# A change to a kernel

A Trainium2 kernel in raw Bass. Each change is traced through the code before it is run; then its result is given, and at the end why.

## The inputs

The reference program's inputs, by name, type and shape:

~~~text
L0_attn_x: float32 [2, 2048, 128]
L0_attn_w_q: float32 [128, 1024]
L0_attn_w_k: float32 [128, 1024]
L0_attn_w_v: float32 [128, 2048]
L0_attn_w_a: float32 [128, 16]
L0_attn_w_b: float32 [128, 16]
L0_attn_w_g: float32 [128, 2048]
L0_attn_w_out: float32 [2048, 128]
L0_attn_A_log: float32 [16]
L0_attn_dt_bias: float32 [16]
L0_attn_conv_q: float32 [1024, 4]
L0_attn_conv_k: float32 [1024, 4]
L0_attn_conv_v: float32 [2048, 4]
L0_attn_norm_w: float32 [128]
L0_ffn_wqkv: float32 [2, 128, 1536]
L0_ffn_q_scale: float32 [2, 64]
L0_ffn_k_scale: float32 [2, 64]
L0_ffn_wo: float32 [2, 512, 128]
L0_ffn_ln_g: float32 [2, 128]
L0_ffn_ln_b: float32 [2, 128]
L0_ffn_w1: float32 [2, 128, 682]
L0_ffn_b1: float32 [2, 682]
L0_ffn_w2: float32 [2, 341, 128]
L0_ffn_b2: float32 [2, 128]
L1_attn_time_maa_x: float32 [128]
L1_attn_time_maa: float32 [4, 1, 1, 128]
L1_attn_maa_w1: float32 [128, 128]
L1_attn_maa_w2: float32 [4, 32, 128]
L1_attn_decay_w1: float32 [64, 128]
L1_attn_decay_w2: float32 [64, 128]
L1_attn_aaa_w1: float32 [16, 128]
L1_attn_aaa_w2: float32 [16, 128]
L1_attn_kkk_w1: float32 [16, 128]
L1_attn_kkk_w2: float32 [16, 128]
L1_attn_gate_w1: float32 [128, 128]
L1_attn_gate_w2: float32 [128, 128]
L1_attn_ma_w1: float32 [16, 128]
L1_attn_ma_w2: float32 [16, 128]
L1_attn_mk_w1: float32 [16, 128]
L1_attn_mk_w2: float32 [16, 128]
L1_attn_time_decay: float32 [128]
L1_attn_time_faaaa: float32 [128]
L1_attn_time_aaaaa: float32 [128]
L1_attn_time_misc_a: float32 [128]
L1_attn_time_misc_k: float32 [128]
L1_attn_Wr: float32 [128, 128]
L1_attn_Wk: float32 [128, 128]
L1_attn_Wv: float32 [128, 128]
L1_attn_Wo: float32 [128, 128]
L1_attn_ln_w: float32 [128]
L1_attn_ln_b: float32 [128]
L1_ffn_wqkv: float32 [2, 128, 1536]
L1_ffn_q_scale: float32 [2, 64]
L1_ffn_k_scale: float32 [2, 64]
L1_ffn_wo: float32 [2, 512, 128]
L1_ffn_ln_g: float32 [2, 128]
L1_ffn_ln_b: float32 [2, 128]
L1_ffn_w1: float32 [2, 128, 682]
L1_ffn_b1: float32 [2, 682]
L1_ffn_w2: float32 [2, 341, 128]
L1_ffn_b2: float32 [2, 128]
~~~

## The kernel

This version passes the check below. Parts that the changes do not touch are left out, as marked.

~~~python
from contextlib import ExitStack, contextmanager
import numpy as np
import concourse.bass as bass
from concourse import mybir
F32 = mybir.dt.float32
ALU = mybir.AluOpType
ACT = mybir.ActivationFunctionType
AX_X = mybir.AxisListType.X
P = 128
B, T, D = 2, 2048, 128
NC = T // P
HALF = P // 2
# ... lines 13 to 32 left out
        cols = np.array([c for c in i if (c // s) % 2 == 0])
# ... lines 34 to 39 left out
    def __init__(self, sem, per, primed=False):
        self.sem, self.per, self.primed = sem, per, primed
    def prime(self, eng):
        assert self.primed
        eng.sem_inc(self.sem, self.per)
    def now(self, turn, k=None):
        k = self.per - 1 if k is None else k
        return self.sem, turn * self.per + (self.per * self.primed + k + 1)
    def before(self, turn, k=None):
# ... lines 49 to 67 left out
        self.eng, self.sem, self.per, self.k, self.turn = eng, sem, per, 0, 0
# ... lines 69 to 84 left out
        ps = ctx.enter_context(nc.psum_tensor("ps_xT", [P, 8, 4, P], F32))
# ... lines 86 to 110 left out
def gated_delta(nc, A, cst, xT, x1T, sems):
    names = ["w_q", "w_k", "w_v", "w_a", "w_b", "w_g", "w_out", "A_log", "dt_bias", "conv_q", "conv_k", "conv_v", "norm_w"]
    W = {n: A["L0_attn_" + n] for n in names}
    with ExitStack() as ctx:
        def sb(name, shape):
            return ctx.enter_context(nc.sbuf_tensor("gd_" + name, shape, F32))
# ... lines 117 to 123 left out
        S = sb("S", [P, H // 2, DV])
        mhalf = sb("mhalf", [P, 2 * H])
        ps = [ctx.enter_context(nc.psum_tensor(f"gd_ps{i}", [P, 512], F32)) for i in range(8)]
# ... lines 127 to 170 left out
        qk = sb("qk", [P, 2 * H, DK])
        v = sb("v", [P, H, DV])
        gate = sb("gate", [P, H, DV])
        qT = sb("qT", [P, H // 2, P])
        kT = sb("kT", [P, H // 2, P])
# ... lines 176 to 179 left out
        X = sb("X", [P, H, P])
# ... lines 181 to 193 left out
        Tm, o, R = gV, decay, v
        PT, yT, y, squares = scratch, X, delta, X
# ... lines 196 to 202 left out
        def sig(name, per, primed=False):
            return Signal(sems("gd_" + name), per, primed)
# ... lines 205 to 211 left out
        t_mm, t_out = sig("qk_turned", 4), sig("qkT", 4)
# ... lines 213 to 233 left out
        SLICE = [2, 3, 0, 1, 4, 5, 6, 7]
# ... lines 235 to 238 left out
        def half(gi):
            return slice(64 * (gi % 2), 64 * (gi % 2) + 64)
# ... lines 241 to 251 left out
        with nc.Block() as block:
# ... lines 253 to 270 left out
            def _(pe):
                w = lambda pair_: pe.wait_ge(*pair_)
                ident = cst[:, C_IDENT:C_IDENT + P]
                def project(n, i):
                    if 2 <= i < 4 or i >= 6:
                        w(proj_out.now(n, i - 2))
                    elif i >= 4:
                        w(t_out.now(n, i - 2))
                    for t in range(TAPS if i < 8 else 1):
                        ins = pe.matmul(ps[4 + i % 2][:], xwin[:, t:t + P] if i < 8 else xwin[:, PAD:PAD + P],
                                        taps[:, t, 512 * SLICE[i]:512 * (SLICE[i] + 1)] if i < 8 else w_g[:, 512 * (i - 8):512 * (i - 7)],
                                        start=(t == 0), stop=(t == TAPS - 1 or i >= 8))
                    ins.then_inc(proj_mm.sem, 1)
# ... lines 284 to 288 left out
                def mid(n):
# ... lines 290 to 295 left out
                    for part, normed in ((1, kn_s), (0, qn_s)):
# ... lines 297 to 304 left out
                        for g0 in range(0, G, 2):
                            w(t_out.now(n, 2 * (1 - part) + g0 // 2))
                            w(exp_s.now(n, g0 + 1) if part else nA_s.now(n, g0 + 1))
                            for k in range(HG):
                                for gi in (g0, g0 + 1):
                                    at = pair(HG * gi + k)
# ... lines 311 to 317 left out
                def late(n, b):
# ... lines 319 to 321 left out
                    for g0 in range(0, G, 2):
                        w(PT_s.now(n, g0 + 1)); w(S_s.before(n, g0 + 1))
                        for k in range(HG):
                            for gi in (g0, g0 + 1):
                                at = pair(HG * gi + k)
# ... lines 327 to 329 left out
                    for g0 in range(0, G, 2):
# ... lines 331 to 334 left out
                        for k in range(HG):
                            for gi in (g0, g0 + 1):
                                at = pair(HG * gi + k)
# ... lines 338 to 409 left out
            def _(act):
                yT_s.prime(act)
                w = lambda pair_: act.wait_ge(*pair_)
                def project(n, i):
                    w(proj_mm.now(n, i))
                    src = ps[4 + i % 2][:]
                    if i < 4:
                        dst = qk[:, 8 * SLICE[i]:8 * (SLICE[i] + 1)].rearrange("p (k two) x -> p two k x", two=2)
                        src = src.rearrange("p (two k x) -> p two k x", two=2, k=4)
                    else:
                        dst = (v[:, 4 * (i - 4):4 * (i - 3)] if i < 8 else gate[:, 4 * (i - 8):4 * (i - 7)]).rearrange("p h x -> p (h x)")
                    act.activation(dst, src, ACT.Silu).then_inc(proj_out.sem, 1)
# ... lines 422 to 426 left out
                def mid(n):
# ... lines 428 to 432 left out
                    for q in range(4):
                        w(t_mm.now(n, q))
                        dst = (kT if q < 2 else qT)[:, 4 * (q % 2):4 * (q % 2) + 4]
# ... lines 436 to 477 left out
            def _(dve):
# ... lines 479 to 488 left out
                def decays(n):
                    w(e_ab_s.now(n))
                    a, t0, t1, t2, t3 = e_ab[:, 0:H], *(t[:] for t in tmp[:4])
# ... lines 492 to 508 left out
                def norms(n):
                    cn.start(n)
                    for i, first in enumerate((H, 0)):
                        w(sq_s.now(n, i))
                        part = slice(first, first + H)
                        cn.link(dve.tensor_reduce(sq_sum[:, part], scratch[:].rearrange("p h (two x) -> p (h two) x", two=2)[:, part], AX_X, ALU.add))
                        if first:
                            dve.tensor_scalar(sq_sum[:, part], sq_sum[:, part], 1e-6, None, ALU.add).then_inc(ss_s.sem, 1)
                        else:
                            dve.tensor_scalar(sq_sum[:, part], sq_sum[:, part], 1e-6, float(DK), ALU.add, ALU.mult).then_inc(ss_s.sem, 1)
                    cn.end()
                    for i, (first, done) in enumerate(((H, kn_s), (0, qn_s))):
                        w(rn_s.now(n, i))
                        part = slice(first, first + H)
                        dve.tensor_tensor(qk[:, part], qk[:, part], r_norm[:, part].unsqueeze(2).to_broadcast([P, H, DK]), ALU.mult).then_inc(done.sem, 1)
# ... lines 524 to 552 left out
                def late(n):
# ... lines 554 to 560 left out
                    for l, s in enumerate(LEVELS):
                        for gi in range(G):
                            w(z_mm.now(n, G * l + gi))
                            mask = cst[:, C_MERGE + 64 * l:C_MERGE + 64 * (l + 1)].unsqueeze(1).to_broadcast([P, HG, 64])
# ... lines 565 to 620 left out
            def _(pool):
# ... lines 622 to 624 left out
                def early(n):
# ... lines 626 to 630 left out
                    for gi in range(G):
                        pool.tensor_tensor(heads(gV, gi), heads(g, gi).unsqueeze(2).to_broadcast([P, HG, P]),
                                           cst[:, C_UPTO:C_UPTO + P].unsqueeze(1).to_broadcast([P, HG, P]), ALU.mult).then_inc(gV_s.sem, 1)
                    for i, first in enumerate((H, 0)):
                        w(ss_s.now(n, i))
                        pool.tensor_tensor(r_norm[:, first:first + H], sq_sum[:, first:first + H], mhalf[:, 0:H], ALU.pow).then_inc(rn_s.sem, 1)
                def mid(n):
                    for gi in range(G):
                        w(exp_s.now(n, gi))
                        pool.tensor_tensor(heads(decay, gi), heads(decay, gi),
                                           cst[:, C_UPTO:C_UPTO + P].unsqueeze(1).to_broadcast([P, HG, P]), ALU.mult).then_inc(dec_s.sem, 1)
                    pool.memset(Tm[:], 0.0).then_inc(Tm_zero.sem, 1)
                def late(n):
                    w(t_mm.now(n)); w(dec_s.now(n))
                    for gi in range(G):
                        pool.tensor_tensor(k_dec(gi), of_group(gi, 1),
                                           heads(decay, gi)[:, :, P - 1:P].to_broadcast([P, HG, DK]), ALU.mult).then_inc(kd_s.sem, 1)
                    w(proj_out.now(n))
                    pool.tensor_tensor(gate[:], gate[:], norm_w[:].unsqueeze(1).to_broadcast([P, H, DV]), ALU.mult).then_inc(gate_s.sem, 1)
                def root(n):
                    for i in range(2):
                        w(oss_s.now(n, i))
                        part = slice(H // 2 * i, H // 2 * (i + 1))
                        pool.tensor_tensor(o_rn[:, part], tmp[4][:, part], mhalf[:, part], ALU.pow).then_inc(orn_s.sem, 1)
# ... lines 655 to 667 left out
AH, AD, WIN = 8, 64, 64
INNER = AH * AD
KEYS = WIN + P
# ... lines 671 to 674 left out
def rope_table():
    f = np.float32
    half = np.arange(0, AD, 2, dtype=f)
    inv = f(1.0) / np.power(f(10000.0), half / f(AD)).astype(f)
    t = np.arange(T, dtype=f)
    fr = (t[:, None] * inv[None, :]).astype(f)
    fr = np.concatenate([fr, fr], -1)
    base = (half + f(0.4 * AD)) / f(1.4 * AD)
    power = (t - f(T // 2)) / f(32.0)
    sc = np.power(base[None, :].astype(np.float64), power[:, None].astype(np.float64))
    sc = np.concatenate([sc, sc], -1)
    cos, sin = np.cos(fr.astype(np.float64)), np.sin(fr.astype(np.float64))
    sin = sin * np.where(np.arange(AD) < AD // 2, -1.0, 1.0)
    return np.stack([cos * sc * 8, sin * sc * 8, cos / sc, sin / sc], 1).astype(f)
def mask_table():
    p = np.arange(P)[:, None]
    i, j = p % WIN, np.arange(P)[None, :] - WIN
    seen = (j <= i) & (j >= i - WIN)
    return np.where(np.stack([seen & ((j >= 0) | (p >= WIN)), seen], 1), 0.0, NEG).astype(np.float32)
class LocalAttention:
    def __init__(self, nc, sems):
        def sig(name, per, primed=False):
# ... lines 697 to 711 stand in the diff
            return Signal(sems("ff_" + name), per, primed)
        self.f_loaded = sems("ff_loaded")
        self.f_h = sigf("h", 2)
        self.f_mean, self.f_xc, self.f_sq, self.f_var = sigf("mean_mm", 2), sigf("centred", 2), sigf("squares", 2), sigf("var_mm", 2)
        self.f_sd, self.f_rs, self.f_spread = sigf("variance", 2), sigf("rstd", 2), sigf("rstd_spread", 2)
        self.f_n, self.f_hn = sigf("scaled", 2), sigf("h_norm", 2)
        self.f_g_mm, self.f_a_mm, self.f_gelu, self.f_h2 = sigf("g_mm", 6), sigf("a_mm", 6, True), sigf("gelu", 6), sigf("hidden", 6)
        self.f_out, self.f_xo = sigf("out_mm", 2), sigf("x_out", 2, True)
        self.f_const = sems("ff_constants")
    def prime(self, nc):
# ... lines 722 to 735 stand in the diff
                self.f_xo.prime(dve)
def ffn_block(nc, A, cst, pre, xo, xa, sems):
    la = LocalAttention(nc, sems)
    la.prime(nc)
    W = {n: A[pre + n] for n in ("wqkv", "q_scale", "k_scale", "wo", "ln_g", "ln_b", "w1", "b1", "w2", "b2")}
    with ExitStack() as ctx:
        def sb(name, shape):
            return ctx.enter_context(nc.sbuf_tensor(pre + "sb_" + name, shape, F32))
        masks = sb("masks", [P, NC, P])
        rope = sb("rope", [P, NC, 4, AD])
        scales = sb("scales", [P, 4, AD])
        wqkv = sb("wqkv", [P, 3 * INNER])
        wo = sb("wo", [P, INNER // P, D])
        w1 = sb("w1", [P, 2 * HID])
        w2 = sb("w2", [P, 3, D])
        vecs = sb("vecs", [P, 9])
        ps = [ctx.enter_context(nc.psum_tensor(f"{pre}ps{i}", [P, 512], F32)) for i in range(8)]
        L = [ps[0:4], ps[4:8]]
        with nc.Block() as block:
# ... lines 755 to 758 left out
            def _(pool):
                pool.wait_ge(la.f_const, 16)
                pool.tensor_copy(masks[:, 2:NC], masks[:, 1:2].to_broadcast([P, NC - 2, P]))
        with nc.Fori(0, DEPTH) as layer:
            one = bass.ds(layer, 1)
            with nc.Block() as block:
                @block.sync
                def _(sp):
                    sp.dma_start(rope[:].rearrange("p c f d -> p c (f d)"), A["rope"].rearrange("(c p) f d -> p c (f d)", p=P)).then_inc(la.loaded, 16)
                    for i, n in enumerate(("q_scale", "k_scale")):
# ... lines 769 to 772 left out
                    sp.dma_start(wqkv[:], W["wqkv"][one].rearrange("o p n -> p (o n)")).then_inc(la.f_loaded, 16)
                    sp.dma_start(wo[:], W["wo"][one].rearrange("o (c p) n -> p (o c) n", p=P)).then_inc(la.f_loaded, 16)
# ... lines 775 to 779 left out
                    for i in range(2):
                        for k, (lo, hi) in enumerate(HID_CUTS):
                            sp.dma_start(vecs[0:hi - lo, 3 + 3 * i + k:4 + 3 * i + k],
                                         W["b1"][one, HID * i + lo:HID * i + hi].rearrange("o p -> p o")).then_inc(la.f_loaded, 16)
# ... lines 784 to 787 left out
                def _(dve):
                    dve.wait_ge(la.loaded, (layer + 1) * (16 * 7))
                    dve.tensor_tensor(rope[:], rope[:], scales[:].unsqueeze(1).to_broadcast([P, NC, 4, AD]), ALU.mult)
            attention_layer(nc, cst, xo, xa, la, masks, rope, wqkv, wo, ps, layer * NC, pre)
            feed_forward(nc, cst, xa, xo, la, w1, w2, vecs, L, layer * (T // FW), pre)
class TileSignal:
    def __init__(self, sem, per, primed=False):
        self.sem, self.per, self.ahead = sem, per, 2 * per * primed
    def prime(self, eng):
        assert self.ahead
        eng.sem_inc(self.sem, self.ahead)
    def now(self, tile, k=None):
        k = self.per - 1 if k is None else k
        return self.sem, tile * self.per + (self.ahead + k + 1)
    def ago(self, tile, back, k=None):
        assert self.ahead
        k = self.per - 1 if k is None else k
        return self.sem, tile * self.per + (self.ahead - back * self.per + k + 1)
def attention_layer(nc, cst, xin, xout, la, masks, rope, wqkv, wo, ps, turn0, pre):
    with ExitStack() as ctx:
        def sb(name, shape):
            return [ctx.enter_context(nc.sbuf_tensor(f"{pre}{name}{i}", shape, F32)) for i in range(2)]
        hT = sb("hT", [P, P])
        sq = sb("sq", [P, 2 * INNER])
        t1, t2 = sb("t1", [P, 2 * INNER]), sb("t2", [P, 2 * INNER])
        v, vs = sb("v", [P, AH, AD + 1]), sb("vs", [P, AH, AD + 1])
        ss, r = sb("ss", [P, 2 * AH]), sb("r", [P, 2 * AH])
        qT, kT = sb("qT", [P, AH // 2, P]), sb("kT", [P, AH // 2, KEYS])
        s, pT = sb("s", [P, 2, AH // 2, P]), sb("pT", [P, 2, AH // 2, P])
        mx, nb, rs = sb("mx", [P, 2, AH // 2]), sb("nb", [P, 2, AH // 2]), sb("rs", [P, 2, AH // 2])
# ... lines 818 to 827 stand in the diff
                dve.memset(mhalf[:], -0.5)
                for b in range(2):
                    dve.memset(v[b][:, :, AD:AD + 1], 1.0)
                    dve.memset(vs[b][:, :, AD:AD + 1], 1.0)
                    dve.memset(vs[b][0:WIN, :, 0:AD], 0.0)
                    dve.memset(kT[b][:, :, 0:WIN], 0.0)
        with nc.Block() as block:
# ... lines 835 to 967 stand in the diff
                        for k in range(4):
                            h = 2 * k + i
# ... lines 970 to 1048 stand in the diff
                        dve.reciprocal(rs[b][:, i], gathered(i)[:, :, AD]).then_inc(la.inv.sem, 1)
                    for i in range(2):
# ... lines 1051 to 1079 stand in the diff
        def sb(name, shape):
            return [ctx.enter_context(nc.sbuf_tensor(f"{pre}f_{name}{i}", shape, F32)) for i in range(2)]
        h, sq = sb("h", [P, FW]), sb("sq", [P, FW])
        var, rstd = sb("var", [P, FW // P]), sb("rstd", [P, FW // P])
        gl, h2 = sb("gl", [P, 3, FW]), sb("h2", [P, 3, FW])
        mhalf = sb("mhalf", [P, FW // P])[0]
        ones, ident = cst[:, C_ONES:C_ONES + P], cst[:, C_IDENT:C_IDENT + P]
        at = lambda b, c, shift=0: bass.ds(c * FW + (b * (PAD + T) + PAD - shift), FW)
        with nc.Block() as block:
            @block.vector
            def _(dve):
                dve.memset(mhalf[:], -0.5)
        with nc.Block() as block:
            @block.gpsimd
            def _(pool):
                w = lambda x: pool.wait_ge(*x)
                with pool.Fori(0, T // FW) as c:
                    n = turn0 + c
                    for b in range(2):
                        w(la.f_sd.now(n, b))
                        pool.tensor_tensor(rstd[b][:], var[b][:], mhalf[:], ALU.pow).then_inc(la.f_rs.sem, 1)
            @block.tensor
            def _(pe):
                w = lambda x: pe.wait_ge(*x)
                with pe.Fori(0, T // FW) as c:
# ... lines 1105 to 1108 left out
                    for b in range(2):
                        w(la.f_sq.now(n, b))
                        for j in range(FW // P):
                            ins = pe.matmul(L[b][1][:, j:j + 1], sq[b][:, P * j:P * (j + 1)], ones[:, 0:1], start=True, stop=True)
# ... lines 1113 to 1133 left out
            def _(act):
                w = lambda x: act.wait_ge(*x)
                with act.Fori(0, T // FW) as c:
                    n = turn0 + c
                    for b in range(2):
                        w(la.f_a_mm.before(n, 3 * b + 2))
                        act.activation(h[b][0:64], xin[0:64, at(b, c)], ACT.Copy)
                        act.activation(h[b][64:128], xin[64:128, at(b, c, 1)], ACT.Copy).then_inc(la.f_h.sem, 1)
# ... lines 1142 to 1173 left out
def post_norm(nc, cst, terms, dst, sems, tag):
    with ExitStack() as ctx:
        def sb(name, shape):
            return [ctx.enter_context(nc.sbuf_tensor(f"{tag}{name}{i}", shape, F32)) for i in range(2)]
        x, sq = sb("x", [P, FW]), sb("sq", [P, FW])
        var, rstd = sb("var", [P, FW // P]), sb("rstd", [P, FW // P])
        mhalf = sb("mhalf", [P, FW // P])[0]
        ps = [[ctx.enter_context(nc.psum_tensor(f"{tag}ps{b}{i}", [P, 512], F32)) for i in range(2)] for b in range(2)]
        ones, ident = cst[:, C_ONES:C_ONES + P], cst[:, C_IDENT:C_IDENT + P]
        at = lambda b, c: bass.ds(c * FW + (b * (PAD + T) + PAD), FW)
        sig = lambda name, primed=False: Signal(sems(tag + name), 2, primed)
        summed, mean, centred, squares = sig("summed"), sig("mean_mm"), sig("centred"), sig("squares")
# ... lines 1186 to 1239 left out
RH, RS = 16, 8
# ... lines 1241 to 1244 left out
CB = T // CS
BLK = 16
# ... lines 1247 to 1258 left out
def wkv_mixer(nc, A, cst, xin, xout, spare):
# ... lines 1260 to 1262 left out
    with ExitStack() as ctx:
        def sb(name, shape):
            return ctx.enter_context(nc.sbuf_tensor("wkv_" + name, shape, F32))
# ... lines 1266 to 1280 left out
def wkv_factors(nc, W, cst, xin, xp, fA, fB, fK, vT, gT, bon, cum, WoT, lnv, sems):
    MAA, R_, K_, V_, GATE, HW, HK, O_ = range(8)
    FT = FW // CB
    with ExitStack() as ctx:
        def sb(name, shape):
            return ctx.enter_context(nc.sbuf_tensor("wf_" + name, shape, F32))
# ... lines 1287 to 1294 left out
        ps = [ctx.enter_context(nc.psum_tensor(f"wf_ps{i}", [P, 512], F32)) for i in range(8)]
        L = [ps[0:4], ps[4:8]]
        ident = cst[:, C_IDENT:C_IDENT + P]
# ... lines 1298 to 1352 left out
        sq = [xm[i][:, 3] for i in range(2)]
        ex, eq, eb, ea = ut, [t[:] for t in hw], [t[:] for t in hk], [t[:] for t in xx]
        def sig(name, per=2, primed=False):
            return Signal(sems("wf_" + name), per, primed)
# ... lines 1357 to 1549 left out
def wkv_steps(nc, A, cst, xp, fA, fB, fK, vT, cum, S, sems):
    with ExitStack() as ctx:
        def sb(name, shape):
            return ctx.enter_context(nc.sbuf_tensor("ws_" + name, shape, F32))
# ... lines 1554 to 1561 left out
        ps_v = [ctx.enter_context(nc.psum_tensor(f"ws_ps_v{i}", [P, RS // 2, B, CB], F32)) for i in range(2)]
# ... lines 1563 to 1566 left out
        v_mm, vk_s = sems("ws_v_mm"), sems("ws_update_v")
        two = lambda t: t.rearrange("p (b n) -> p b n", b=B)
        v4, k4, a4, b4 = (two(t[:, 0:B * T]) for t in (vT, fK, fA, fB))
        at = lambda t: slice(CB * t, CB * (t + 1))
        rows = lambda t, b, n, s: t[:, b, at(s)].unsqueeze(1).to_broadcast([P, n, CB])
# ... lines 1572 to 1670 left out
        ident = cst[:, C_IDENT:C_IDENT + P]
        headsum = cst[:, C_HEADS:C_HEADS + P]
        head = cst[:, C_HEAD:C_HEAD + RH]
        ps_s = [ctx.enter_context(nc.psum_tensor(f"wo_ps_s{i}", [P, 512], F32)) for i in range(2)]
# ... lines 1675 to 1677 left out
        zero, m_s, t_mm, ev_s = (sems("wo_" + n) for n in ("zero", "M_spread", "M_turned", "MT"))
# ... lines 1679 to 1713 left out
                def residual(k, b):
                    dve.wait_ge(o_mm, nth(k, b) + 1)
                    dve.tensor_tensor(xout[:, tok(k, b)], ps_m[b][:], xin[:, tok(k, b)], ALU.add).then_inc(out_s, 1)
# ... lines 1717 to 1774 left out
                def project(k, b):
                    pe.wait_ge(g_s, nth(k, b) + 1)
                    pe.matmul(ps_m[b][:], WoT[:], y[b][:], start=True, stop=True).then_inc(o_mm, 1)
# ... lines 1778 to 1813 left out
                def squares(k, b):
                    act.wait_ge(cen_s, nth(k, b) + 1)
                    act.activation(ysq[b][:], y[b][:], ACT.Square).then_inc(sq_s, 1)
# ... lines 1817 to 1865 left out
        ps = ctx.enter_context(nc.psum_tensor("out_ps", [P, 8, 4, P], F32))
# ... lines 1867 to 1923 left out
    arrays.update(constants=constant_table(), rope=rope_table(), masks=mask_table(), wkv_constants=wkv_table())
# ... lines 1925 to 1930 left out
~~~

## The check

Each version is built for the chip and then run in the instruction-level simulator with its race detector on. The run must end, and the outputs must be finite and agree with the reference within bounds. A version can fail by a data race, a semaphore race, a deadlock, NaN or inf, wrong values, a read of memory that it has not written, or a refusal by the build. The simulator fills memory that was never written with NaN and refuses most reads of bytes that still belong to an earlier tile.

## Change 1, to the kernel above

~~~diff
--- before.py
+++ after.py
@@ -697,15 +697,17 @@
             return TileSignal(sems("la_" + name), per, primed)
         self.loaded = sems("la_loaded")
         self.h = sig("h", 1)
-        self.qkv_mm = sig("qkv_mm", 3, True)
-        self.sq, self.v, self.rope = sig("squares", 2), sig("v", 1), sig("rope", 2)
-        self.ssum, self.ss, self.r = sig("sum_of_squares", 2), sig("ss", 2), sig("inv_norm", 2)
-        self.ksum, self.qk = sig("keys_added", 1), sig("qk", 2)
-        self.t_mm, self.qkT = sig("qk_turned", 2), sig("qkT", 2)
+        self.k_mm, self.q_mm, self.v_mm = sig("k_mm", 1), sig("q_mm", 1), sig("v_mm", 1, True)
+        self.rot_k, self.rot_q = sig("k_rotated", 1), sig("q_rotated", 1)
+        self.sq_k, self.sq_q, self.sum_k, self.sum_q = sig("k_squares", 1), sig("q_squares", 1), sig("k_square_sums", 1), sig("q_square_sums", 1)
+        self.ss_k, self.ss_q, self.r_k, self.r_q = sig("k_ss", 1), sig("q_ss", 1), sig("k_inv_norm", 1), sig("q_inv_norm", 1)
+        self.k_sum, self.q_sum, self.k_normed = sig("k_added", 1), sig("q_added", 1), sig("k_normed", 1)
+        self.tk_mm, self.tq_mm = sig("k_turned", 1), sig("q_turned", 1)
+        self.kT, self.qT, self.v = sig("kT", 1, True), sig("qT", 1, True), sig("v", 2, True)
         self.sim_mm, self.masked, self.top = sig("sim_mm", 2), sig("masked", 2, True), sig("max", 2)
-        self.nb, self.kh, self.p = sig("neg_max", 2), sig("k_halo", 1, True), sig("p", 2)
+        self.nb, self.kh, self.p = sig("neg_max", 2), sig("k_halo", 1, True), sig("p", 2, True)
         self.pt_mm, self.pT = sig("p_turned", 2), sig("pT", 2)
-        self.av_mm, self.vh, self.inv = sig("av_mm", 1), sig("v_halo", 1, True), sig("inv_sums", 2)
+        self.av_mm, self.vh, self.inv = sig("av_mm", 2), sig("v_halo", 1, True), sig("inv_sums", 2)
         self.o, self.ot_mm, self.oT = sig("o", 2, True), sig("o_turned", 1), sig("oT", 1)
         self.out_mm, self.xo = sig("out_mm", 1), sig("x_out", 1, True)
         def sigf(name, per, primed=False):
@@ -722,14 +724,18 @@
         with nc.Block() as block:
             @block.tensor
             def _(pe):
-                self.qkv_mm.prime(pe)
+                self.v_mm.prime(pe)
                 self.f_a_mm.prime(pe)
             @block.scalar
             def _(act):
-                self.vh.prime(act)
+                self.kT.prime(act)
+                self.qT.prime(act)
+                self.v.prime(act)
+                self.p.prime(act)
             @block.vector
             def _(dve):
                 self.kh.prime(dve)
+                self.vh.prime(dve)
                 self.o.prime(dve)
                 self.masked.prime(dve)
                 self.xo.prime(dve)
@@ -818,10 +824,24 @@
         o, oT = sb("o", [P, AH // 2, 2, AD]), sb("oT", [P, INNER // P, P])
         mhalf = ctx.enter_context(nc.sbuf_tensor(pre + "mhalf", [P, AH], F32))
         ident = cst[:, C_IDENT:C_IDENT + P]
+        Q, K = slice(0, INNER), slice(INNER, 2 * INNER)
+        ps_k, ps_q, ps_v, ps_o = ps[0], ps[1], ps[2], ps[7]
+        ps_s, ps_p = ps[3:5], ps[5:7]
         half = lambda i: slice(64 * i, 64 * i + 64)
         at = lambda b, c, shift=0: bass.ds(c * P + (b * (PAD + T) + PAD - shift), P)
         tile = lambda b, c: turn0 * 2 + (2 * c + b)
-        gathered = lambda i: ps[6 + i][:, 0:4 * (AD + 1)].rearrange("p (k x) -> p k x", k=4)
+        gathered = lambda i: ps_p[i][:, 0:4 * (AD + 1)].rearrange("p (k x) -> p k x", k=4)
+        by_head = lambda x: x.rearrange("p (h d) -> p h d", h=AH)
+        ahead = lambda b, c, n: ((b + n) % 2, c + (b + n) // 2)
+        outside = lambda c: isinstance(c, int) and not 0 <= c < NC
+        def pipeline(eng, step):
+            for t in range(-3, 0):
+                step(t % 2, t // 2)
+            with eng.Fori(0, NC - 2) as c:
+                step(0, c)
+                step(1, c)
+            for t in range(2 * NC - 4, 2 * NC):
+                step(t % 2, t // 2)
         with nc.Block() as block:
             @block.vector
             def _(dve):
@@ -835,133 +855,162 @@
             @block.gpsimd
             def _(pool):
                 w = lambda x: pool.wait_ge(*x)
-                def project(b, c):
+                def normed(b, c):
+                    if outside(c):
+                        return
                     t = tile(b, c)
-                    w(la.rope.now(t, 0))
-                    ks = t1[b][:, INNER:2 * INNER]
-                    pool.tensor_tensor(ks, ks, t2[b][:, INNER:2 * INNER], ALU.add).then_inc(la.ksum.sem, 1)
-                    w(la.rope.now(t, 1))
-                    pool.tensor_tensor(t1[b][:, 0:INNER], t1[b][:, 0:INNER], t2[b][:, 0:INNER], ALU.add).then_inc(la.qk.sem, 1)
-                    w(la.ss.now(t, 0))
                     rk, rq = r[b][:, AH:2 * AH], r[b][:, 0:AH]
-                    pool.tensor_tensor(rk, ss[b][:, AH:2 * AH], mhalf[:, 0:AH], ALU.pow).then_inc(la.r.sem, 1)
-                    w(la.ksum.now(t)); w(la.r.now(t, 0))
-                    k3 = ks.rearrange("p (h d) -> p h d", h=AH)
-                    pool.tensor_tensor(k3, k3, rk.unsqueeze(2).to_broadcast([P, AH, AD]), ALU.mult).then_inc(la.qk.sem, 1)
-                    w(la.ss.now(t, 1))
-                    pool.tensor_tensor(rq, ss[b][:, 0:AH], mhalf[:, 0:AH], ALU.pow).then_inc(la.r.sem, 1)
-                project(0, 0)
-                project(1, 0)
-                with pool.Fori(0, NC - 1) as c:
-                    project(0, c + 1)
-                    project(1, c + 1)
+                    w(la.rot_k.now(t))
+                    pool.tensor_tensor(t1[b][:, K], t1[b][:, K], t2[b][:, K], ALU.add).then_inc(la.k_sum.sem, 1)
+                    w(la.ss_k.now(t))
+                    pool.tensor_tensor(rk, ss[b][:, AH:2 * AH], mhalf[:, 0:AH], ALU.pow).then_inc(la.r_k.sem, 1)
+                    w(la.k_sum.now(t)); w(la.r_k.now(t))
+                    k3 = by_head(t1[b][:, K])
+                    pool.tensor_tensor(k3, k3, rk.unsqueeze(2).to_broadcast([P, AH, AD]), ALU.mult).then_inc(la.k_normed.sem, 1)
+                    w(la.rot_q.now(t))
+                    pool.tensor_tensor(t1[b][:, Q], t1[b][:, Q], t2[b][:, Q], ALU.add).then_inc(la.q_sum.sem, 1)
+                    w(la.ss_q.now(t)); w(la.p.ago(t, 2))
+                    pool.tensor_tensor(rq, ss[b][:, 0:AH], mhalf[:, 0:AH], ALU.pow).then_inc(la.r_q.sem, 1)
+                def step(b, c):
+                    normed(*ahead(b, c, 3))
+                pipeline(pool, step)
             @block.tensor
             def _(pe):
                 w = lambda x: pe.wait_ge(*x)
-                def project(b, c):
+                def project_k(b, c):
+                    if outside(c):
+                        return
                     t = tile(b, c)
-                    w(la.h.now(t))
-                    for j in (1, 0, 2):
-                        if j < 2:
-                            w(la.masked.ago(t, 1, j))
-                        pe.matmul(ps[j][:], hT[b][:], wqkv[:, INNER * j:INNER * (j + 1)], start=True, stop=True).then_inc(la.qkv_mm.sem, 1)
-                def turn_qk(b, c, j):
+                    w(la.h.now(t)); w(la.kT.ago(t, 1))
+                    pe.matmul(ps_k[:], hT[b][:], wqkv[:, INNER:2 * INNER], start=True, stop=True).then_inc(la.k_mm.sem, 1)
+                def project_q(b, c):
+                    if outside(c):
+                        return
                     t = tile(b, c)
-                    w(la.qk.now(t, j))
-                    if j:
-                        w(la.v.now(t))
+                    w(la.qT.ago(t, 1))
+                    pe.matmul(ps_q[:], hT[b][:], wqkv[:, 0:INNER], start=True, stop=True).then_inc(la.q_mm.sem, 1)
+                def project_v(b, c):
+                    if outside(c):
+                        return
+                    t = tile(b, c)
+                    w(la.v.ago(t, 1))
+                    pe.matmul(ps_v[:], hT[b][:], wqkv[:, 2 * INNER:3 * INNER], start=True, stop=True).then_inc(la.v_mm.sem, 1)
+                def turn_k(b, c):
+                    if outside(c):
+                        return
+                    w(la.k_normed.now(tile(b, c)))
                     for k in range(4):
-                        c0 = INNER * j + P * k
-                        ins = pe.transpose(ps[3 - j][:, P * k:P * (k + 1)], t1[b][:, c0:c0 + P], ident)
-                    ins.then_inc(la.t_mm.sem, 1)
+                        ins = pe.transpose(ps_k[:, P * k:P * (k + 1)], t1[b][:, INNER + P * k:INNER + P * (k + 1)], ident)
+                    ins.then_inc(la.tk_mm.sem, 1)
+                def turn_q(b, c):
+                    if outside(c):
+                        return
+                    t = tile(b, c)
+                    w(la.q_sum.now(t)); w(la.sq_q.now(t))
+                    for k in range(4):
+                        ins = pe.transpose(ps_q[:, P * k:P * (k + 1)], t1[b][:, P * k:P * (k + 1)], ident)
+                    ins.then_inc(la.tq_mm.sem, 1)
                 def scores(b, c):
+                    if outside(c):
+                        return
                     t = tile(b, c)
-                    w(la.qkT.now(t)); w(la.sq.now(t))
+                    w(la.kT.now(t)); w(la.qT.now(t))
+                    w(la.masked.ago(t, 1))
                     for k in range(4):
                         for i in range(2):
                             for wd in range(2):
                                 rows = half(wd) if k or i or wd else slice(0, P)
-                                ins = pe.matmul(ps[i][rows, P * k:P * (k + 1)], qT[b][half(i), k, rows],
+                                ins = pe.matmul(ps_s[i][rows, P * k:P * (k + 1)], qT[b][half(i), k, rows],
                                                 kT[b][half(i), k, WIN * wd:WIN * wd + P], start=True, stop=True)
                             if k == 3:
                                 ins.then_inc(la.sim_mm.sem, 1)
-                def turn_p(b, c):
+                def turn_p(b, c, i):
+                    if outside(c):
+                        return
                     t = tile(b, c)
-                    w(la.xo.ago(t, 1))
-                    for i in range(2):
-                        w(la.p.now(t, i))
-                        for k in range(4):
-                            ins = pe.transpose(ps[4 + i][:, P * k:P * (k + 1)], s[b][:, i, k], ident)
-                        ins.then_inc(la.pt_mm.sem, 1)
-                def values(b, c):
+                    w(la.p.now(t, i)); w(la.o.ago(t, 1, i))
+                    for k in range(4):
+                        ins = pe.transpose(ps_p[i][:, P * k:P * (k + 1)], s[b][:, i, k], ident)
+                    ins.then_inc(la.pt_mm.sem, 1)
+                def values(b, c, i):
+                    if outside(c):
+                        return
                     t = tile(b, c)
-                    w(la.pT.now(t)); w(la.v.now(t)); w(la.o.ago(t, 1))
+                    w(la.pT.now(t, i)); w(la.v.now(t)); w(la.vh.ago(t, 2))
                     for k in range(4):
-                        for i in range(2):
-                            for wd in range(2):
-                                ins = pe.matmul(gathered(i)[half(wd), k], pT[b][:, i, k, half(wd)], (v if wd else vs)[b][:, 2 * k + i], start=True, stop=True)
+                        for wd in range(2):
+                            ins = pe.matmul(gathered(i)[half(wd), k], pT[b][:, i, k, half(wd)], (v if wd else vs)[b][:, 2 * k + i], start=True, stop=True)
                     ins.then_inc(la.av_mm.sem, 1)
                 def turn_o(b, c):
+                    if outside(c):
+                        return
                     t = tile(b, c)
-                    w(la.o.now(t))
+                    w(la.o.now(t)); w(la.xo.ago(t, 1))
                     for k in range(4):
-                        ins = pe.transpose(ps[4][:, P * k:P * (k + 1)], o[b][:, k].rearrange("p i d -> p (i d)"), ident)
+                        ins = pe.transpose(ps_o[:, P * k:P * (k + 1)], o[b][:, k].rearrange("p i d -> p (i d)"), ident)
                     ins.then_inc(la.ot_mm.sem, 1)
                 def output(b, c):
+                    if outside(c):
+                        return
                     w(la.oT.now(tile(b, c)))
                     for k in range(4):
-                        ins = pe.matmul(ps[5][:, 0:P], wo[:, k], oT[b][:, k], start=(k == 0), stop=(k == 3))
+                        ins = pe.matmul(ps_o[:, 0:P], wo[:, k], oT[b][:, k], start=(k == 0), stop=(k == 3))
                     ins.then_inc(la.out_mm.sem, 1)
-                def score_alone(b, c):
-                    turn_qk(b, c, 0)
-                    turn_qk(b, c, 1)
-                    scores(b, c)
-                def score_and_gather(b1, c1, b, c):
-                    turn_p(b, c)
-                    turn_qk(b1, c1, 0)
-                    values(b, c)
-                    turn_qk(b1, c1, 1)
-                    scores(b1, c1)
+                def step(b, c):
+                    project_k(*ahead(b, c, 3))
+                    project_q(*ahead(b, c, 3))
+                    scores(*ahead(b, c, 2))
+                    project_v(*ahead(b, c, 2))
+                    turn_p(*ahead(b, c, 1), 0)
                     turn_o(b, c)
+                    turn_p(*ahead(b, c, 1), 1)
                     output(b, c)
-                project(0, 0)
-                score_alone(0, 0)
-                project(1, 0)
-                with pe.Fori(0, NC - 1) as c:
-                    score_and_gather(1, c, 0, c)
-                    project(0, c + 1)
-                    score_and_gather(0, c + 1, 1, c)
-                    project(1, c + 1)
-                score_and_gather(1, NC - 1, 0, NC - 1)
-                turn_p(1, NC - 1)
-                values(1, NC - 1)
-                turn_o(1, NC - 1)
-                output(1, NC - 1)
+                    turn_k(*ahead(b, c, 3))
+                    values(*ahead(b, c, 1), 0)
+                    turn_q(*ahead(b, c, 3))
+                    values(*ahead(b, c, 1), 1)
+                pipeline(pe, step)
             @block.scalar
             def _(act):
                 w = lambda x: act.wait_ge(*x)
                 def shifted(b, c):
-                    w(la.qkv_mm.ago(tile(b, c), 2))
+                    if outside(c):
+                        return
+                    w(la.v_mm.ago(tile(b, c), 2))
                     act.activation(hT[b][0:64], xin[0:64, at(b, c)], ACT.Copy)
                     act.activation(hT[b][64:128], xin[64:128, at(b, c, 1)], ACT.Copy).then_inc(la.h.sem, 1)
-                def project(b, c):
+                def squares(b, c):
+                    if outside(c):
+                        return
                     t = tile(b, c)
-                    for i, j in enumerate((1, 0)):
-                        if i == 1:
-                            w(la.qkv_mm.now(t, 2)); w(la.vh.ago(t, 2))
-                            vp = ps[2][:].rearrange("p (h d) -> p h d", h=AH)
-                            act.activation(v[b][:, :, 0:AD], vp, ACT.Copy)
-                            act.activation(vs[b][WIN:P, :, 0:AD], vp[0:WIN], ACT.Copy).then_inc(la.v.sem, 1)
-                        w(la.rope.now(t, i))
-                        act.activation(sq[b][:, INNER * j:INNER * (j + 1)], ps[j][:], ACT.Square).then_inc(la.sq.sem, 1)
+                    w(la.k_mm.now(t))
+                    act.activation(sq[b][:, K], ps_k[:], ACT.Square).then_inc(la.sq_k.sem, 1)
+                    w(la.q_mm.now(t))
+                    act.activation(sq[b][:, Q], ps_q[:], ACT.Square).then_inc(la.sq_q.sem, 1)
                 def copy_q(b, c):
-                    w(la.t_mm.now(tile(b, c), 0))
-                    act.activation(qT[b][:].rearrange("p h x -> p (h x)"), ps[3][:], ACT.Copy).then_inc(la.qkT.sem, 1)
+                    if outside(c):
+                        return
+                    w(la.tq_mm.now(tile(b, c)))
+                    act.activation(qT[b][:].rearrange("p h x -> p (h x)"), ps_q[:], ACT.Copy).then_inc(la.qT.sem, 1)
                 def copy_k(b, c):
+                    if outside(c):
+                        return
                     t = tile(b, c)
-                    w(la.t_mm.now(t, 1)); w(la.kh.ago(t, 2))
-                    act.activation(kT[b][:, :, WIN:KEYS], ps[2][:].rearrange("p (h x) -> p h x", h=4), ACT.Copy).then_inc(la.qkT.sem, 1)
+                    w(la.tk_mm.now(t)); w(la.kh.ago(t, 2))
+                    act.activation(kT[b][:, :, WIN:KEYS], ps_k[:].rearrange("p (h x) -> p h x", h=4), ACT.Copy).then_inc(la.kT.sem, 1)
+                def copy_v(b, c):
+                    if outside(c):
+                        return
+                    t = tile(b, c)
+                    w(la.v_mm.now(t)); w(la.vh.ago(t, 2))
+                    act.activation(v[b][:, :, 0:AD], by_head(ps_v[:]), ACT.Copy).then_inc(la.v.sem, 1)
+                def copy_v_shifted(b, c):
+                    if outside(c):
+                        return
+                    act.activation(vs[b][WIN:P, :, 0:AD], by_head(ps_v[0:WIN]), ACT.Copy).then_inc(la.v.sem, 1)
                 def exponentials(b, c):
+                    if outside(c):
+                        return
                     t = tile(b, c)
                     for i in range(2):
                         w(la.nb.now(t, i))
@@ -970,79 +1019,96 @@
                             ins = act.activation(s[b][:, i, k], s[b][:, i, k], ACT.Exp, scale=r[b][:, h:h + 1], bias=nb[b][:, i, k:k + 1])
                         ins.then_inc(la.p.sem, 1)
                 def copy_p(b, c):
+                    if outside(c):
+                        return
                     for i in range(2):
                         w(la.pt_mm.now(tile(b, c), i))
-                        act.activation(pT[b][:, i].rearrange("p k x -> p (k x)"), ps[4 + i][:], ACT.Copy).then_inc(la.pT.sem, 1)
-                def keep_v(b, c):
-                    w(la.av_mm.now(tile(b, c)))
-                    act.activation(vs[b][0:WIN, :, 0:AD], v[b][P - WIN:P, :, 0:AD], ACT.Copy).then_inc(la.vh.sem, 1)
+                        act.activation(pT[b][:, i].rearrange("p k x -> p (k x)"), ps_p[i][:], ACT.Copy).then_inc(la.pT.sem, 1)
                 def copy_o(b, c):
+                    if outside(c):
+                        return
                     w(la.ot_mm.now(tile(b, c)))
-                    act.activation(oT[b][:].rearrange("p k x -> p (k x)"), ps[4][:], ACT.Copy).then_inc(la.oT.sem, 1)
-                def score_and_gather(b1, c1, b, c):
-                    copy_p(b, c)
-                    copy_q(b1, c1)
-                    copy_k(b1, c1)
-                    keep_v(b, c)
+                    act.activation(oT[b][:].rearrange("p k x -> p (k x)"), ps_o[:], ACT.Copy).then_inc(la.oT.sem, 1)
+                def step(b, c):
+                    shifted(*ahead(b, c, 3))
+                    copy_q(*ahead(b, c, 2))
+                    squares(*ahead(b, c, 3))
+                    exponentials(*ahead(b, c, 1))
                     copy_o(b, c)
-                    exponentials(b1, c1)
-                shifted(0, 0)
-                shifted(1, 0)
-                project(0, 0)
-                copy_q(0, 0)
-                copy_k(0, 0)
-                exponentials(0, 0)
-                project(1, 0)
-                with act.Fori(0, NC - 1) as c:
-                    shifted(0, c + 1)
-                    score_and_gather(1, c, 0, c)
-                    project(0, c + 1)
-                    shifted(1, c + 1)
-                    score_and_gather(0, c + 1, 1, c)
-                    project(1, c + 1)
-                score_and_gather(1, NC - 1, 0, NC - 1)
-                copy_p(1, NC - 1)
-                keep_v(1, NC - 1)
-                copy_o(1, NC - 1)
+                    copy_p(*ahead(b, c, 1))
+                    copy_v(*ahead(b, c, 2))
+                    copy_k(*ahead(b, c, 3))
+                    copy_v_shifted(*ahead(b, c, 2))
+                pipeline(act, step)
             @block.vector
             def _(dve):
                 w = lambda x: dve.wait_ge(*x)
-                def rotate(b, c):
+                def rotate(b, c, x, cols, j):
+                    xh = by_head(x)
+                    a, z = by_head(t1[b][:, cols]), by_head(t2[b][:, cols])
+                    tb = [rope[:, bass.ds(c, 1), 2 * j + i, :].to_broadcast([P, AH, AD]) for i in range(2)]
+                    dve.tensor_tensor(a, xh, tb[0], ALU.mult)
+                    dve.tensor_tensor(z[:, :, 0:32], xh[:, :, 32:64], tb[1][:, :, 0:32], ALU.mult)
+                    return dve.tensor_tensor(z[:, :, 32:64], xh[:, :, 0:32], tb[1][:, :, 32:64], ALU.mult)
+                def rotate_k(b, c):
+                    if outside(c):
+                        return
+                    w(la.k_mm.now(tile(b, c)))
+                    rotate(b, c, ps_k[:], K, 1).then_inc(la.rot_k.sem, 1)
+                def rotate_q(b, c):
+                    if outside(c):
+                        return
+                    w(la.q_mm.now(tile(b, c)))
+                    rotate(b, c, ps_q[:], Q, 0).then_inc(la.rot_q.sem, 1)
+                def norm_k(b, c):
+                    if outside(c):
+                        return
                     t = tile(b, c)
-                    for i, j in enumerate((1, 0)):
-                        w(la.qkv_mm.now(t, i))
-                        for i, dst in enumerate((t1, t2)):
-                            d = dst[b][:, INNER * j:INNER * (j + 1)].rearrange("p (h d) -> p h d", h=AH)
-                            x = ps[j][:].rearrange("p (h d) -> p h d", h=AH)
-                            tb = rope[:, bass.ds(c, 1), 2 * j + i, :].to_broadcast([P, AH, AD])
-                            if i == 0:
-                                dve.tensor_tensor(d, x, tb, ALU.mult)
-                            else:
-                                dve.tensor_tensor(d[:, :, 0:32], x[:, :, 32:64], tb[:, :, 0:32], ALU.mult)
-                                dve.tensor_tensor(d[:, :, 32:64], x[:, :, 0:32], tb[:, :, 32:64], ALU.mult).then_inc(la.rope.sem, 1)
-                def norms(b, c, i):
+                    sk = ss[b][:, AH:2 * AH]
+                    w(la.sq_k.now(t))
+                    dve.tensor_reduce(sk, by_head(sq[b][:, K]), AX_X, ALU.add).then_inc(la.sum_k.sem, 1)
+                    w(la.sum_k.now(t))
+                    dve.scalar_tensor_tensor(sk, sk, 1e-24, sk, ALU.max, ALU.max).then_inc(la.ss_k.sem, 1)
+                def norm_q(b, c):
+                    if outside(c):
+                        return
                     t = tile(b, c)
-                    j = 1 - i
-                    w(la.sq.now(t, i))
-                    sj = ss[b][:, AH * j:AH * (j + 1)]
-                    dve.tensor_reduce(sj, sq[b][:, INNER * j:INNER * (j + 1)].rearrange("p (h d) -> p h d", d=AD), AX_X, ALU.add).then_inc(la.ssum.sem, 1)
-                    w(la.ssum.now(t, i))
-                    dve.scalar_tensor_tensor(sj, sj, 1e-24, sj, ALU.max, ALU.max).then_inc(la.ss.sem, 1)
-                def scores(b, c):
+                    sk = ss[b][:, 0:AH]
+                    w(la.sq_q.now(t))
+                    dve.tensor_reduce(sk, by_head(sq[b][:, Q]), AX_X, ALU.add).then_inc(la.sum_q.sem, 1)
+                    w(la.sum_q.now(t))
+                    dve.scalar_tensor_tensor(sk, sk, 1e-24, sk, ALU.max, ALU.max).then_inc(la.ss_q.sem, 1)
+                def mask(b, c):
+                    if outside(c):
+                        return
                     t = tile(b, c)
                     for i in range(2):
                         w(la.sim_mm.now(t, i))
-                        dve.tensor_tensor(s[b][:, i], ps[i][:].rearrange("p (k x) -> p k x", k=4),
+                        dve.tensor_tensor(s[b][:, i], ps_s[i][:].rearrange("p (k x) -> p k x", k=4),
                                           masks[:, bass.ds(c, 1), :].to_broadcast([P, 4, P]), ALU.add).then_inc(la.masked.sem, 1)
+                def maxima(b, c):
+                    if outside(c):
+                        return
+                    t = tile(b, c)
                     for i in range(2):
                         w(la.masked.now(t, i))
                         dve.tensor_reduce(mx[b][:, i], s[b][:, i], AX_X, ALU.max).then_inc(la.top.sem, 1)
-                    w(la.r.now(t, 1))
+                    w(la.r_q.now(t))
                     for i in range(2):
                         w(la.top.now(t, i))
                         dve.scalar_tensor_tensor(nb[b][:, i], mx[b][:, i], -1.0, r[b][:, i:AH:2], ALU.mult, ALU.mult).then_inc(la.nb.sem, 1)
+                def keep_k(b, c):
+                    if outside(c):
+                        return
                     dve.tensor_copy(kT[b][:, :, 0:WIN], kT[b][:, :, P:P + WIN]).then_inc(la.kh.sem, 1)
+                def keep_v(b, c):
+                    if outside(c):
+                        return
+                    w(la.av_mm.now(tile(b, c)))
+                    dve.tensor_copy(vs[b][0:WIN, :, 0:AD], v[b][P - WIN:P, :, 0:AD]).then_inc(la.vh.sem, 1)
                 def scale_o(b, c):
+                    if outside(c):
+                        return
                     t = tile(b, c)
                     w(la.av_mm.now(t))
                     for i in range(2):
@@ -1051,29 +1117,22 @@
                         w(la.inv.now(t, i))
                         dve.tensor_tensor(o[b][:, :, i], gathered(i)[:, :, 0:AD], rs[b][:, i].unsqueeze(2).to_broadcast([P, 4, AD]), ALU.mult).then_inc(la.o.sem, 1)
                 def residual(b, c):
+                    if outside(c):
+                        return
                     w(la.out_mm.now(tile(b, c)))
-                    dve.tensor_tensor(xout[:, at(b, c)], ps[5][:, 0:P], xin[:, at(b, c)], ALU.add).then_inc(la.xo.sem, 1)
-                def score_and_gather(b1, c1, b, c):
-                    norms(b1, c1, 0)
-                    norms(b1, c1, 1)
+                    dve.tensor_tensor(xout[:, at(b, c)], ps_o[:, 0:P], xin[:, at(b, c)], ALU.add).then_inc(la.xo.sem, 1)
+                def step(b, c):
                     scale_o(b, c)
-                    scores(b1, c1)
-                rotate(0, 0)
-                norms(0, 0, 0)
-                norms(0, 0, 1)
-                scores(0, 0)
-                rotate(1, 0)
-                with dve.Fori(0, NC - 1) as c:
-                    score_and_gather(1, c, 0, c)
-                    residual(0, c)
-                    rotate(0, c + 1)
-                    score_and_gather(0, c + 1, 1, c)
-                    residual(1, c)
-                    rotate(1, c + 1)
-                score_and_gather(1, NC - 1, 0, NC - 1)
-                residual(0, NC - 1)
-                scale_o(1, NC - 1)
-                residual(1, NC - 1)
+                    keep_v(b, c)
+                    rotate_k(*ahead(b, c, 3))
+                    norm_k(*ahead(b, c, 3))
+                    rotate_q(*ahead(b, c, 3))
+                    mask(*ahead(b, c, 2))
+                    norm_q(*ahead(b, c, 3))
+                    maxima(*ahead(b, c, 2))
+                    keep_k(*ahead(b, c, 2))
+                    residual(b, c)
+                pipeline(dve, step)
 FW = 512
 def feed_forward(nc, cst, xin, xout, la, w1, w2, vecs, L, turn0, pre):
     with ExitStack() as ctx:
~~~

### Trace

1. Hunks in order.
   - Signals: `qkv_mm`, `rope`, `sq`, `ss`, `r`, `qk`, `t_mm`, `qkT` are split into per-q/k/v signals. `kT`, `qT`, `v`, `p`, `v_mm` are primed. `v`, `av_mm` get per 2.
   - Prime: `v_mm` on PE; `kT`, `qT`, `v`, `p` on ACT; `vh` moves to DVE.
   - Names: `ps_k`=bank 0, `ps_q`=1, `ps_v`=2, `ps_s`=3,4, `ps_p`=5,6, `ps_o`=7. `pipeline` is added.
   - Pool: `normed`. PE: new step order. ACT: `squares` and copies. DVE: rotations, norms, masks, `keep_v`, `residual`.

2. Loop bounds. NC=16. `pipeline` runs t=-3..-1, then 14 `Fori` trips (tiles 0..27), then 28..31. At t=-3, b=1, c=-2, and `ahead(...,3)` gives (0, 0), tile 0. The last `Fori` step is b=1, c=13, reaching c=15. At t=29, three ahead has c=16, and `outside` stops it. Each stage covers tiles 0..31 once.

3. Signal arithmetic. For `p`, `ahead` is 4. `p.ago(t, 2)` asks 2t+2, which is the prime plus tiles 0..t-2. For `o.ago(t, 1, i)`, the value is 2t+4-2+i+1, the increment of half i in tile t-1. Each primed signal is primed by the engine that later increments it: `vh` on DVE matches `keep_v`, and `v_mm` on PE matches `project_v`. No second incrementing engine appears.

4. Could the order deadlock? At step s, PE's `project_k(s+3)` needs `h(s+3)` and `kT(s+2)`; ACT issues the first at once and finished the second one step earlier. `project_q(s+3)` needs `qT(s+2)`, and ACT's `copy_q` precedes `squares`. `turn_p(s+1)` needs exponentials of s+1, whose `nb` came from DVE step s-1, and `o(s)`, first on DVE. `turn_k(s+3)` follows `output(s)`, whose `oT(s)` precedes ACT's wait for `tk_mm`. Pool's `p.ago(t, 2)` needs ACT's exponentials of s+1, which wait on nothing from this pool step. DVE's `r_q(s+2)` came from the previous pool step. No cycle.

5. Start at s=-2: `scores(0)` asks `masked` for a primed value and needs `kT(0)`, `qT(0)`. ACT performs `copy_k(0)` at the end of step -3 and `copy_q(0)` in step -2 before `squares(1)`. It proceeds.

6. Can ACT overwrite `sq[0][:, Q]` of tile 0 at tile 2 before `norm_q(0)`? `q_mm(2)` comes after PE's `turn_k(1)`, which waits `k_normed(1)`. Pool produced that after `w(la.ss_q.now(t))` for tile 0. Closed for every t by the same chain. The K half follows through `k_normed(t-2)`.

7. `t1`, `t2`: `rotate_k(t)` waits `k_mm(t)`, issued on PE after `turn_k(t-2)`, and matmuls complete in program order. Pool's reads precede `k_normed`. The Q half: `turn_q(t-2)` waited `q_sum`. Ordered.

8. `r[b][:, 0:AH]` is read by ACT as the exponential scale and by DVE in `maxima`. `w(la.p.ago(t, 2))` covers both, since `p` follows `nb`. `ss` Q is rewritten by DVE after its own `maxima(t-2)` wait on `r_q`.

9. `kT` halo: `keep_k(t)` follows both `sim_mm` waits in `mask(t)`, so the old halo has been read. `copy_k(t+2)` waits `kh(t)`, and `scores(t+2)` waits `kT(t+2)`, carrying the halo. `qT`: `turn_q(t)` is issued after `scores(t-2)`.

10. `v`/`vs`: `copy_v(t)` waits `vh.ago(t, 2)`. Values of t-2 ran on PE at step t-3, before `project_v(t)` at t-2. `keep_v` waits both `av_mm` counts. `values` waits `vh.ago(t, 2)`, so the halo written on DVE is seen. The copy moves partitions 64:128 to 0:64 with one SBUF input; legal.

11. `s`, `nb`, `pT`, `o`, `oT`: `sim_mm(t)` comes after PE's `turn_p(t-2)`, which waited `p(t-2)`. `pt_mm(t)` comes after `values(t-2)`. `scale_o(t)` follows `residual(t-1)`, whose `out_mm` implies `turn_o(t-2)`. Ordered.

12. Bank 7: `turn_o` waits `xo.ago(t, 1)`; `output` waits `oT`; `residual` waits `out_mm`. Banks 5,6: `turn_p` waits `o.ago(t, 1, i)`, `values` waits `pT.now(t, i)`. Banks 3,4: `masked.ago(t, 1)`. Bank 2: ACT is the only reader, and `v.ago(t, 1)` asks both copies. Every PE write is held behind earlier readers.

13. Banks 0,1, readers against each other. The old ACT code did `w(la.rope.now(t, i))` before the square, so it read `ps[j]` only after DVE's rotation. That wait is gone. ACT now does `w(la.k_mm.now(t))` and reads `ps_k[:]`; DVE does `w(la.k_mm.now(tile(b, c)))` and `rotate(b, c, ps_k[:], K, 1)` reads the same 128 partitions, 512 columns. Does another line order them?

14. For tile 0 at step -3, ACT does `shifted(0)`, then the square on `k_mm` = 1. DVE's `scale_o`, `keep_v` are outside, so it starts `rotate_k(0)` on the same value. Neither wait names the other engine's product: `rot_k` is awaited only by pool, and `sq_k` by DVE only in `norm_k`, after the rotation. Both start at one increment, and three DVE reads overlap one ACT read.

15. Bank 1 repeats this: the second square waits `q_mm`, `rotate_q` waits `q_mm`. DVE has passed `w(la.sq_k.now(t))` by then, but that orders only the K square. In a middle trip `scale_o` may delay DVE, yet nothing orders the pair.

16. Both are reads, so the bytes do not conflict. The Trainium skill's PSUM page nevertheless counts ScalarE-read with VectorE-read on one bank and quadrant as `PSUM_COLLISION`, measured on every execute, with readers getting wrong data. Whether the simulator's detector reports a pair of reads is not settled by any printed line. Apart from showing through DVE that the matmul was complete, which `k_mm` and `q_mm` now show directly, the removed wait had no data purpose for the squares, since rotation leaves PSUM unchanged; its other effect was keeping the two readers apart.

17. Values are otherwise unchanged: k is normalised before `turn_k`, q through the exponential's scale, and the mask uses the same c. Ten more semaphores are requested; the total cannot be formed.

18. Weighing: dependencies, counts and order close everywhere except the unordered ACT and DVE reads of banks 0 and 1, met on the first tile. The forecast is a PSUM bank conflict; the main doubt is a detector that ignores two reads.

Verdict before the run: it fails with a data race (chance of passing: 45 in 100).

### Result

The version failed with a data race.

~~~text
PsumBankConflict: PSUM bank conflict (core 0): Activation READ(L0_ffn_ps0) and the earlier DVE READ(L0_ffn_ps0) both use PSUM bank 0, partitions 0-31, and nothing orders them: the earlier instruction is DVE instruction #4943 and engine Activation is only synchronized with DVE instructions through #4940.
Prior Instruction I-4753 : DVE TensorTensor out=[dt.float32@L0_ffn_t20_set+544:[[1024, 128], [64, 8], [1, 32]]] in=[dt.float32@L0_ffn_ps0_set:[[512, 128], [64, 8], [1, 32]], dt.float32@L0_ffn_sb_rope_set+224:[[4096, 128], [0, 8], [1, 32]]] op=AluOpType.mult  update:S[la_k_rotated]++1
Current Instruction I-4427 : ACT Activation wait:S[la_k_mm]>=R[Activation_tmp_4421] out=[dt.float32@L0_ffn_sq0_set+512:[[1024, 128], [1, 512]]] in=[dt.float32@L0_ffn_ps0_set:[[512, 128], [1, 512]], 0, 1, 0] func=ActivationFunctionType.Square  update:S[la_k_squares]++1
~~~

## Trying a fix

Steps 13 and 14 found it: the Activation Square and DVE's last rotation multiply (#4943) both read L0_ffn_ps0, bank 0, while Activation knows DVE only through #4940. Step 15's bank 1 twin needs the same cure: each square must wait for its rotation, as the old rope wait ensured.

~~~diff
--- before.py
+++ after.py
@@ -984,7 +984,7 @@
                         return
                     t = tile(b, c)
-                    w(la.k_mm.now(t))
+                    w(la.rot_k.now(t))
                     act.activation(sq[b][:, K], ps_k[:], ACT.Square).then_inc(la.sq_k.sem, 1)
-                    w(la.q_mm.now(t))
+                    w(la.rot_q.now(t))
                     act.activation(sq[b][:, Q], ps_q[:], ACT.Square).then_inc(la.sq_q.sem, 1)
                 def copy_q(b, c):
~~~

`rot_k` and `rot_q` are raised by each rotation's last multiply, itself behind `k_mm` or `q_mm`, so one wait orders each square after both. No cycle appears: `rotate_k` needs no square of its tile, and `rotate_q` needs only the K square, already issued. DVE's earlier `scale_o` needs values from PE's previous step. No semaphore or space is added. The remaining risk is a second fault hidden by the first. Chance of passing: 88 in 100.

The patched version passed the check.

The run confirms that the two waits order the squares behind the rotations and that no hidden fault shows; the patched version was not run on a chip. The patch cures the fault. It gives up the overlap of each rotation with its square, which one bank does not allow anyway. `rotate_k` and `rotate_q` could instead wait for the squares. The bank 1 wait was not tested alone.

## Why change 1 failed

The deciding rule is that two engines' accesses to one PSUM bank and quadrant must be ordered, reads included: the message says that nothing orders these two, and the Trainium skill's PSUM page says that two engines must not access one bank and quadrant at once. `w(la.rope.now(t, i))` kept it before the change.

On a chip. That page measured ScalarE-read with VectorE-read raising `PSUM_COLLISION` on 20 of 20 executes, colliding readers mostly getting wrong data. This kernel on a chip: not run.

The trace in hindsight. The forecast before the first run was right. Steps 13 and 14 decided it, and they hold. The recount agrees: `p.ago(t, 2)` asks 2t+2, steps run over tiles -3 to 31, and 21 signals replace 11, ten more.

The result settles the doubt of step 16: the detector does report a pair of reads. Step 14's first tile fits the message, whose buffers are those of b=0, but the message names no tile.

Step 15's second pair, bank 1, is not in the message. The patched version does not have it, since the Q square there waits `rot_q`. Its pass also bears out step 18, which found the other dependencies closed.

To carry over. When a rewrite of the waits touches two engines that use the same quadrant of one PSUM bank, even if both only read it, check that some chain of waits still orders one access after the other's completion, because a wait with no data purpose may be what keeps two readers of a bank apart.
